# A change to a kernel

A Trainium2 kernel in raw Bass. Each change is traced through the code before it is run; then its result is given, and at the end why.

## The inputs

The reference program's inputs, by name, type and shape:

~~~text
x: float32 [8, 512, 256]
ctx_1024: float32 [8, 512, 256]
L0_attn_w_q: float32 [16, 64, 256]
L0_attn_w_k: float32 [16, 64, 256]
L0_attn_w_v: float32 [16, 64, 256]
L0_attn_w_o: float32 [1024, 256]
L0_xattn_Wq: float32 [256, 256]
L0_xattn_Wk: float32 [256, 256]
L0_xattn_Wv: float32 [256, 256]
L0_ffn_g1: float32 [256]
L0_ffn_g2: float32 [256]
L0_ffn_Wq: float32 [256, 256]
L0_ffn_Wkc: float32 [64, 256]
L0_ffn_Wvc: float32 [64, 256]
L0_ffn_Wo: float32 [256, 256]
L0_ffn_Wr: float32 [8, 256]
L0_ffn_expert_bias: float32 [8]
L0_ffn_sW1: float32 [256, 256]
L0_ffn_sW2: float32 [256, 256]
L0_ffn_sW3: float32 [256, 256]
L0_ffn_eW1: float32 [8, 256, 256]
L0_ffn_eW2: float32 [8, 256, 256]
L0_ffn_eW3: float32 [8, 256, 256]
~~~

## The kernel

This version passes the check below. Parts that the changes do not touch are left out, as marked.

~~~python
from contextlib import ExitStack
import numpy as np
import concourse.bass as bass
from concourse import mybir
F32 = mybir.dt.float32
F16 = mybir.dt.float16
BF16 = mybir.dt.bfloat16
ALU = mybir.AluOpType
ACT = mybir.ActivationFunctionType
AX = mybir.AxisListType
P = 128
T = 512
C = 256
CK = C // P
TT = T // P
WS = 16.0
LN_EPS = 1e-5
NEG = -1e30
def after(eng, sem, n):
    if n > 0:
        eng.wait_ge(sem, n)
class Names:
    def __init__(self, nc, mem, keep, prefix):
        self.nc, self.mem, self.keep, self.prefix = nc, mem, keep, prefix
    def sb(self, name, shape, dt):
        return self.mem.enter_context(self.nc.sbuf_tensor(f"{self.prefix}_{name}", shape, dt))
    def ps(self, name):
        return self.mem.enter_context(self.nc.psum_tensor(f"{self.prefix}_{name}", [P, T], F32))
    def sem(self, name):
        return self.keep.enter_context(self.nc.semaphore(f"{self.prefix}_{name}"))
def split_terms(w_hi, w_lo, x_hi, x_lo):
    return ((w_hi, x_hi), (w_lo, x_hi), (w_hi, x_lo))
class Consts:
    def __init__(self, nc, ctx):
        def sb(name, shape, dt):
            return ctx.enter_context(nc.sbuf_tensor(name, shape, dt))
# ... lines 37 to 42 left out
        self.ready = ctx.enter_context(nc.semaphore("consts_ready"))
# ... lines 44 to 52 left out
        eng.affine_select(out=self.mask_qk[:, :], in_=self.mask_qk[:, :], compare_op=ALU.is_ge, fill=NEG,
                          base=0, pattern=[[-1, P]], channel_multiplier=1).then_inc(self.ready, 1)
        eng.affine_select(out=self.mask_kq[:, :], in_=self.mask_kq[:, :], compare_op=ALU.is_ge, fill=NEG,
                          base=0, pattern=[[1, P]], channel_multiplier=-1).then_inc(self.ready, 1)
        eng.memset(self.neg_half[:, :], -0.5).then_inc(self.ready, 1)
def turned(eng, bank, x16, k):
    for kc in range(CK):
# ... lines 60 to 77 left out
    def load(self, eng, i):
        if i < len(self.chunks):
            after(eng, self.split_done, i + 1 - self.buffers)
            eng.dma_start(self.staged(i), self.chunks[i][0]).then_inc(self.landed[i % self.buffers], 16)
    def high(self, eng, i):
        _, hi, _, gain = self.chunks[i]
        eng.wait_ge(self.landed[i % self.buffers], 16 * (i // self.buffers + 1))
        eng.activation(hi, self.staged(i), ACT.Copy, scale=WS if gain is None else gain).then_inc(self.hi_done, 1)
    def low(self, eng, i):
        _, hi, lo, gain = self.chunks[i]
        eng.wait_ge(self.landed[i % self.buffers], 16 * (i // self.buffers + 1))
        eng.wait_ge(self.hi_done, i + 1)
        eng.scalar_tensor_tensor(out=lo, in0=self.staged(i), scalar=WS if gain is None else gain, in1=hi,
                                 op0=ALU.mult, op1=ALU.subtract).then_inc(self.split_done, 1)
def self_attention(nc, keep, mem, k, x_res, x_dram, wqk_dram, wv_dram, wo_dram, B):
    H, D = 16, 64
    GH = 4
# ... lines 95 to 99 left out
    sb, ps, sem = names.sb, names.ps, names.sem
# ... lines 101 to 132 left out
    RS = sb("RS", [P, T], F32)
    Y = sb("Y", [P, 2, T], F32)
# ... lines 135 to 137 left out
    pS = [ps("pS0"), ps("pS1")]
# ... lines 139 to 148 left out
    s_s, s_e, s_av = sem("scores"), sem("exp"), sem("av")
    s_ln, s_rc, s_y = sem("ln"), sem("recip"), sem("y")
    s_yh, s_yl = sem("yhi"), sem("ylo")
# ... lines 152 to 173 left out
        kc, at = SLOTS[sl][-1]
# ... lines 175 to 241 left out
        def weighted_values(u, i):
            j, sl = i // NS, i % NS
            eng.wait_ge(s_e, US * u + i + 1)
            if sl == 0:
                after(eng, s_y, GH * u + j - 1)
            if i == 0:
                eng.wait_ge(s_vout, 2 * u + 2)
            for kc, at in SLOTS[sl]:
                m = eng.matmul(pa[j % 2][:, P * kc:T], V[:, u % 2, kc, j, :], PR[:, i % 4, at:at + T - P * kc],
                               start=(kc == 0), stop=(kc == TT - 1))
            m.then_inc(s_av, 1)
# ... lines 253 to 360 left out
    def vector_program(eng):
# ... lines 362 to 421 left out
        for s in range(NU + 1):
# ... lines 423 to 428 left out
            for i in range(US):
# ... lines 430 to 440 left out
                first, rest = maxima_of(i)
# ... lines 442 to 524 left out
def cross_attention(nc, keep, mem, k, x_res, ctx_dram, scratch, wq_dram, wk_dram, wv_dram, B, spent):
    H, D = 16, 16
    GH = 4
    NG = H // GH
    NP = H // 2
# ... lines 530 to 535 left out
    sb, ps, sem = names.sb, names.ps, names.sem
# ... lines 537 to 559 left out
    YS = sb("YS", [P, T], F32)
# ... lines 561 to 565 left out
    pS = [ps("pS0"), ps("pS1")]
# ... lines 567 to 573 left out
    s_st, s_one = sem("stored"), sem("ones_placed")
# ... lines 575 to 578 left out
    s_s, s_e, s_av = sem("scores"), sem("exp"), sem("av")
# ... lines 580 to 614 left out
    def tensor_program(eng):
# ... lines 616 to 666 left out
        def scores(u, i):
# ... lines 668 to 676 left out
        def weighted_values(u, kc, half):
            b, g = u // NG, u % NG
            if half == 0:
                eng.wait_ge(s_e, SU * u + GH * (kc + 1))
                if kc == 0:
                    after(eng, s_ys, u)
                    eng.wait_ge(s_vo, 2 * b + 2)
            q = slice(half * HT, (half + 1) * HT)
            for j in range(GH):
                m = eng.matmul(pa[2 * D * j:2 * D * (j + 1), q], V[:, b % 2, kc, GH * g + j, :], PR[:, kc, j, q],
                               start=(kc == 0 and half == 0), stop=(kc == TT - 1), skip_group_check=True)
            if half == 1:
                m.then_inc(s_av, 1)
# ... lines 690 to 794 left out
    def scalar_program(eng):
# ... lines 796 to 818 left out
        def exponentials(u, i):
# ... lines 820 to 936 left out
    def gpsimd_program(eng):
# ... lines 938 to 950 left out
        def residual(u):
            b, g = u // NG, u % NG
            eng.wait_ge(s_ot, u + 1)
            xr = x_res[:, b * TT:(b + 1) * TT, g * GH * D:(g + 1) * GH * D]
# ... lines 955 to 1066 left out
def side_by_side(*threads):
    at = [next(t, None) for t in threads]
    while any(a is not None for a in at):
        n = min((a, i) for i, a in enumerate(at) if a is not None)[1]
# ... lines 1071 to 1078 stand in the diff
            for i, steps in enumerate(threads):
# ... lines 1080 to 1089 stand in the diff
                t = max(t, free.get(e, 0.0))
                self.at.setdefault((e, name), t)
                free[e] = t + us
                t += us + self.HOP
# ... lines 1094 to 1099 stand in the diff
    def enter_context(self, context):
        handle = self.stack.enter_context(context)
        self.handles.append(handle)
        return handle
class Group:
    def __init__(self, nc, n, first, count, ER):
        self.first, self.count = first, count
# ... lines 1107 to 1113 left out
        self.made = nc.dram_tensor(f"made{n}", [self.tiles * P, C], F32, kind="Internal").ap()
def moe_block(nc, keep, mem, k, x_res, out_dram, d, B):
    NE = 9
    ER = NE - 1
    n2 = max(1, B // 4)
    groups = [Group(nc, 0, 0, B - n2, ER), Group(nc, 1, B - n2, n2, ER)]
# ... lines 1120 to 1139 left out
def moe_attention(nc, keep, mem, k, x_res, d, B, groups, shared):
    H, D = 4, 64
    NE = 9
    ER = NE - 1
# ... lines 1144 to 1147 left out
    sb, ps, sem = names.sb, names.ps, names.sem
# ... lines 1149 to 1192 left out
    MR = sb("MR", [P, 2, 2, T], F16)
# ... lines 1194 to 1199 left out
    RS = sb("RS", [P, T], F32)
    Y = sb("Y", [P, 2, T], F32)
# ... lines 1202 to 1205 left out
    L, E = (sb(n, [P, TT, ER], F32) for n in ("L", "E"))
# ... lines 1207 to 1211 left out
    before = sb("before", [P, P], BF16)
    ones16 = sb("ones16", [P, P], BF16)
    RK = sb("RK", [P, TT, ER], F32)
# ... lines 1215 to 1232 left out
    pS = [ps("pS0"), ps("pS1")]
    pv, pu = ps("pv"), ps("pu")
# ... lines 1235 to 1237 left out
    s_m1, s_m2, s_m3, s_r1 = sem("m1"), sem("m2"), sem("m3"), sem("rms1")
    s_nhi, s_nlo, s_xt, s_xe = sem("nhi"), sem("nlo"), sem("xt"), sem("xe")
# ... lines 1240 to 1246 stand in the diff
    s_log, s_lm, s_rx, s_re, s_r = sem("logits"), sem("logits_max"), sem("router_in"), sem("router_exp"), sem("router_step")
    s_h1, s_th, s_a, s_h3, s_hh = sem("h1"), sem("tanh"), sem("a"), sem("h3"), sem("h")
    s_hhi, s_hlo, s_o, s_acc = sem("hhi"), sem("hlo"), sem("o"), sem("acc")
    s_hot, s_rk, s_rko, s_slot, s_idx = sem("hot"), sem("rank"), sem("rank_out"), sem("slots"), sem("sent_at")
# ... lines 1251 to 1253 left out
    TABLE_STEPS = 23
    def base_at(b):
        return b + (1 if b >= groups[1].first else 0)
    def group_of(b):
        return 1 if b >= groups[1].first else 0
    def group_end(b):
# ... lines 1260 to 1266 stand in the diff
                 (("NP2", b), [("NP1", b)] + of(("XR", b - 3), ("F3", b - 3)), [("POOL", 5.5)]),
                 (("N4", b), [("NP2", b)] + of(("XT", b - 1, 1)), [("ACT", 2.0), ("DVE", 1.2)])]
        front += [(("XT", b, h), [("N4", b)] + of(("NM", b - 1)), [("PE", 0.5), ("DVE", 0.7)]) for h in range(2)]
        front += [(("QK", b, 0), [("XT", b, 1)] + of(("S", b - 2, 7)), [("PE", 1.3), ("ACT", 0.6), ("DVE", 0.7)]),
                  (("QK", b, 1), [("XT", b, 1)], [("PE", 1.3), ("ACT", 0.6), ("DVE", 0.7)]),
                  (("QK", b, 2), [("QK", b, 0)], [("PE", 1.3), ("ACT", 0.6), ("DVE", 0.7)]),
                  (("V", b), [("QK", b, 1)] + of(("AV", b - 2, 7)), [("PE", 0.8), ("ACT", 0.4)])]
        front += [(("MX", b, i), [("MX", b, i - 1) if i else ("QK", b, 2), ("V", b)], [("PE", 0.3), ("DVE", 1.4)])
# ... lines 1275 to 1317 stand in the diff
        for b in range(B):
            yield from thread(b)
    def half(side):
        return slice(side * D, (side + 1) * D)
    def tensor_program(eng):
# ... lines 1323 to 1330 left out
        def front(b):
# ... lines 1332 to 1369 left out
            eng.transpose(pf[0][0:16, 0:P], NM[:, :], k.id32[:, :]).then_inc(s_nt, 1)
        def scores(b, i):
# ... lines 1372 to 1378 stand in the diff
                    r = half(side)
                    l, q = ((K[0][r, par, ks], Q[0][r, par, pair, :]), (K[1][r, par, ks], Q[0][r, par, pair, :]),
                            (K[0][r, par, ks], Q[1][r, par, pair, :]), (first_row[r, :], MR[r, par, pair, :]))[n]
                    if n == 0:
                        after(eng, s_e, 16 * b + 2 * i - 1 + side)
                    m = eng.matmul(pS[side][:, :], l, q, start=(n == 0), stop=(n == 3))
                    if n == 3:
                        m.then_inc(s_s, 1)
# ... lines 1387 to 1402 stand in the diff
        def all_scores(b):
            for i in range(8):
# ... lines 1405 to 1427 stand in the diff
            n = 0
            for kc in range(CK):
# ... lines 1430 to 1433 left out
        def back(b):
            for h in range(2):
                yield at("PE", "FT", b, h)
                eng.wait_ge((s_fhi, s_flo)[h], TT * (b + 1))
# ... lines 1438 to 1456 left out
            for h in range(2):
# ... lines 1458 to 1461 left out
                for tt in range(2):
                    t = 2 * h + tt
                    n = 0
                    for c in range(CK):
                        for l, r in split_terms(*(z[:, 0, c, :] for z in w2), *(z[:, c, t * P:(t + 1) * P] for z in H16)):
# ... lines 1467 to 1472 stand in the diff
            a = A16[:, :, :]
            eng.matmul(pb[1][:, 0:TT * ER], before[:, :], a.rearrange("p t e -> p (t e)"), start=True, stop=False,
# ... lines 1475 to 1480 left out
                m = eng.matmul(pb[1][:, TT * ER:(TT + 1) * ER], ones16[:, :], a[:, t, :], start=False, stop=(t == TT - 1),
                               skip_group_check=True)
# ... lines 1483 to 1489 stand in the diff
            eng.wait_ge(s_r1, b + 1)
            eng.wait_ge(s_xc, b + 1)
            after(eng, s_xt, 2 * b)
            for t in range(TT):
                eng.activation(n16[0][:, t, :], X[:, b % 3, t, :], ACT.Copy, scale=r1[:, t:t + 1]).then_inc(s_nhi, 1)
        def front(b):
# ... lines 1496 to 1505 left out
            eng.activation(V[:, b % 2, :, :], pf[1][:, 0:TT * D].rearrange("p (t d) -> p t d", t=TT), ACT.Copy,
                           scale=1 / WS).then_inc(s_vo, 1)
# ... lines 1508 to 1510 left out
            eng.activation(NMT[:, :], pf[0][0:16, 0:P], ACT.Copy).then_inc(s_ne, 1)
        def exponentials(b):
            for i in range(8):
                yield at("ACT", "S", b, i)
                for side in range(2):
                    eng.wait_ge(s_s, 16 * b + 2 * i + side + 1)
# ... lines 1517 to 1522 stand in the diff
                after(eng, s_y, 2 * b + pair)
                eng.activation(RS[:, :], pu[:, :], ACT.Ln).then_inc(s_ln, 1)
                eng.wait_ge(s_ln, 2 * b + pair + 1)
                eng.activation(RS[:, :], RS[:, :], ACT.Exp, scale=-1.0).then_inc(s_rc, 1)
                yield at("ACT", "YS", b, pair)
                eng.wait_ge(s_y, 2 * b + pair + 1)
                after(eng, s_wo, 2 * b)
                eng.activation(YT[0][:, pair, :], Y[:, pair, :], ACT.Copy).then_inc(s_yh, 1)
        def back(b):
# ... lines 1532 to 1539 left out
            for t in range(TT):
                eng.activation(N2[:, b % 2, t, 0, :], X[:, b % 3, t, :], ACT.Copy, scale=r2[:, t:t + 1]).then_inc(s_fhi, 1)
            for c in range(CK):
                yield at("ACT", "H1", b, c)
# ... lines 1544 to 1557 stand in the diff
        def splits():
            for n in range(ATT, NW):
                yield at("ACT", "SPLIT", n)
                weights.high(eng, n)
# ... lines 1562 to 1568 stand in the diff
            for t in range(TT):
# ... lines 1570 to 1583 left out
        def front(b):
# ... lines 1585 to 1595 left out
            for i in range(8):
                yield at("DVE", "MX", b, i)
                for side in range(2):
                    eng.wait_ge(s_mx, 16 * b + 2 * i + side + 1)
                    if i == 0 and side == 0:
# ... lines 1601 to 1617 stand in the diff
        def logits(b):
            eng.wait_ge(s_rt, b + 1)
            after(eng, s_re, 2 * b)
            eng.scalar_tensor_tensor(out=L[:, :, :], in0=pb[0][:, 0:TT * ER].rearrange("p (t e) -> p t e", t=TT),
                                     scalar=1 / WS, in1=bias[:, :].unsqueeze(1).to_broadcast([P, TT, ER]),
                                     op0=ALU.mult, op1=ALU.add).then_inc(s_log, 1)
            eng.wait_ge(s_log, b + 1)
            eng.tensor_reduce(M[:, :], L[:, :, :], AX.X, ALU.max).then_inc(s_lm, 1)
            eng.wait_ge(s_lm, b + 1)
            eng.tensor_tensor(L[:, :, :], L[:, :, :], wide(M[:, :]), ALU.subtract).then_inc(s_rx, 1)
        def route_softmax(b):
            eng.wait_ge(s_re, 2 * b + 1)
            eng.tensor_reduce(R[:, :], E[:, :, :], AX.X, ALU.add).then_inc(s_r, 1)
            eng.wait_ge(s_r, NR * b + 1)
            eng.reciprocal(R[:, :], R[:, :]).then_inc(s_r, 1)
            eng.wait_ge(s_r, NR * b + 2)
            eng.tensor_tensor(E[:, :, :], E[:, :, :], wide(R[:, :]), ALU.mult).then_inc(s_r, 1)
            eng.wait_ge(s_r, NR * b + 3)
        def route_top2(b):
            for t in range(TT):
                i = eng.max(M8[:, t, :], E[:, t, :])
            i.then_inc(s_r, 1)
            eng.wait_ge(s_r, NR * b + 4)
            for t in range(TT):
                i = eng.max_index(I8[:, t, :], M8[:, t, :], E[:, t, :])
            i.then_inc(s_r, 1)
            eng.tensor_tensor(M[:, :], M8[:, :, 1], M8[:, :, 0], ALU.subtract).then_inc(s_rx, 1)
            eng.wait_ge(s_r, NR * b + 5)
            eng.tensor_copy(IF[:, :, :], I8[:, :, 0:2]).then_inc(s_r, 1)
            eng.wait_ge(s_r, NR * b + 6)
            after(eng, s_rk, b)
            eng.tensor_tensor(hot[:, b, :, :, :], iota[:, :].unsqueeze(1).unsqueeze(1).to_broadcast([P, 2, TT, ER]),
                              IF[:, :, :].rearrange("p t n -> p n t").unsqueeze(3).to_broadcast([P, 2, TT, ER]),
                              ALU.is_equal).then_inc(s_hot, 1)
            eng.wait_ge(s_hot, 2 * b + 1)
            eng.tensor_tensor(A16[:, :, :], hot[:, b, 0, :, :], hot[:, b, 1, :, :], ALU.add).then_inc(s_hot, 1)
        def route_weights(b):
            eng.wait_ge(s_re, 2 * b + 2)
            eng.tensor_scalar(R[:, :], G[:, :], 1.0, WS, ALU.add, ALU.mult).then_inc(s_r, 1)
            eng.wait_ge(s_r, NR * b + 7)
            eng.reciprocal(weight[:, b, 0, :], R[:, :]).then_inc(s_r, 1)
            eng.wait_ge(s_r, NR * b + 8)
            eng.tensor_tensor(weight[:, b, 1, :], weight[:, b, 0, :], G[:, :], ALU.mult).then_inc(s_r, 1)
# ... lines 1661 to 1674 left out
        def table(n):
# ... lines 1676 to 1679 left out
            steps = TABLE_STEPS * n
# ... lines 1681 to 1721 left out
        def back(b):
            yield at("DVE", "F3", b)
            for t in range(TT):
                eng.wait_ge(s_fhi, TT * b + t + 1)
                eng.scalar_tensor_tensor(out=N2[:, b % 2, t, 1, :], in0=X[:, b % 3, t, :], scalar=r2[:, t:t + 1],
                                         in1=N2[:, b % 2, t, 0, :], op0=ALU.mult, op1=ALU.subtract).then_inc(s_flo, 1)
# ... lines 1728 to 1734 left out
            for c in range(CK):
                yield at("DVE", "H1", b, c)
# ... lines 1737 to 1754 stand in the diff
                eng.wait_ge(s_xr, b + 1)
# ... lines 1756 to 1761 stand in the diff
                yield at("DVE", "TB", b)
                table(group_end(b))
        def splits():
            for n in range(ATT, NW):
                yield at("DVE", "SPLIT", n)
                weights.low(eng, n)
        eng.memset(ones32[:, :], 1.0).then_inc(s_pre, 1)
        eng.memset(ones16[:, :], 1.0).then_inc(s_pre, 1)
        eng.memset(MR[:, :, :, :].rearrange("p a b t -> p (a b t)").bitcast(F32), 0.0).then_inc(s_pre, 1)
        eng.memset(shared["zero_rows"][:, :], 0.0).then_inc(s_pre, 1)
        eng.wait_ge(s_g, 32)
        eng.tensor_scalar(gw[:, :, :], gg[:, :, :], WS, None, ALU.mult).then_inc(s_gw, 1)
        eng.wait_ge(s_gw, 1)
        for n in range(ATT):
# ... lines 1776 to 1782 stand in the diff
            eng.wait_ge(s_ve, b + 1)
# ... lines 1784 to 1786 left out
            eng.tensor_tensor(m1[:, :], mv[:, :, 1], rs[:, :], ALU.mult).then_inc(s_m1, 1)
            eng.wait_ge(s_m1, b + 1)
            eng.tensor_tensor(m2[:, :], m1[:, :], rs[:, :], ALU.mult).then_inc(s_m2, 1)
# ... lines 1790 to 1800 left out
        def adds(b):
            for j in range(4):
                yield at("POOL", "AD", b, j)
                eng.wait_ge(s_av, 8 * b + 2 * j + 1)
# ... lines 1805 to 1811 stand in the diff
                eng.tensor_tensor(YT[1][:, pair, :], Y[:, pair, :], YT[0][:, pair, :], ALU.subtract).then_inc(s_yl, 1)
        def back(b):
            yield at("POOL", "NP3", b)
            eng.wait_ge(s_sq, TT * (b + 1))
            eng.tensor_scalar(ms[:, :], ssq[:, :], 1 / C, RMS_EPS, ALU.mult, ALU.add).then_inc(s_ms, 1)
# ... lines 1817 to 1820 left out
            xr = x_res[:, b * TT:(b + 1) * TT, :]
            eng.tensor_tensor(xr, xr, X[:, b % 3, :, :], ALU.add).then_inc(s_xr, 1)
            for c in range(CK):
# ... lines 1824 to 1834 stand in the diff
                                           in_=N2[:, b % 2, t, :, :].rearrange("p a c -> p (a c)"),
# ... lines 1836 to 1854 left out
        eng.affine_select(out=before[:, :], in_=before[:, :], compare_op=ALU.is_gt, fill=0.0, base=0,
                          pattern=[[1, P]], channel_multiplier=-1).then_inc(s_pre, 1)
        eng.wait_ge(s_pre, 14)
        eng.affine_select(out=upto[:, :, :], in_=upto[:, :, :], compare_op=ALU.is_ge, fill=0.0, base=0,
# ... lines 1859 to 1865 stand in the diff
        for i in range(weights.buffers):
            weights.load(eng, i)
# ... lines 1868 to 1874 left out
        def front(b):
# ... lines 1876 to 1888 left out
def moe_experts(nc, keep, mem, k, x_res, out_dram, B, groups, shared):
    NE = 9
    ER = NE - 1
    names = Names(nc, mem, keep, "e")
    sb, sem = names.sb, names.sem
    def banks(name, n):
# ... lines 1895 to 1901 stand in the diff
    H16 = [sb(f"H16_{n}", [P, 2, 2, C], F16) for n in ("hi", "lo")]
    ht = sb("ht", [P, 2, 2, 2, CK, P], F16)
    eo = sb("eo", [P, 2, 2, C], F32)
# ... lines 1905 to 1909 left out
    s_tail, s_ld = sem("tails"), [sem(f"loaded{n}") for n in range(XB)]
    s_xt, s_xe, s_h, s_th, s_a, s_hh = sem("xt"), sem("xe"), sem("h"), sem("tanh"), sem("a"), sem("hh")
    s_hi, s_lo, s_ht, s_he, s_o, s_eo = sem("hi"), sem("lo"), sem("ht"), sem("he"), sem("o"), sem("eo")
    s_st = [sem("stored0"), sem("stored1")]
    s_ga, s_cmb, s_out = [sem("gathered0"), sem("gathered1")], sem("combined"), sem("out")
    pairs = [(n, q) for n, g in enumerate(groups) for q in range(g.tiles // 2)]
    NP = len(pairs)
# ... lines 1917 to 1925 left out
    def row(n, what, j):
        o = (0, groups[n].tiles)[what] + j
        return shared["table"][n][0:1, o:o + 1]
    def tensor_program(eng):
        expert = {}
        def turn_rows(p):
            eng.wait_ge(s_ld[p % XB], 32 * (p // XB + 1))
            after(eng, s_xe, p)
            for h in range(2):
                for c in range(4):
# ... lines 1936 to 1953 stand in the diff
            eng.wait_ge(s_lo, p + 1)
# ... lines 1955 to 1961 left out
        def make(p):
            eng.wait_ge(s_he, p + 1)
            after(eng, s_eo, p - 1)
            for h in range(2):
                e = expert[p, h]
                i = 0
                for c in range(CK):
                    for x, ww in ((0, 0), (0, 1), (1, 0)):
                        m = eng.matmul(pO[p % 2][:, 0, h * C:(h + 1) * C], ht[:, p % 2, h, x, c, :],
# ... lines 1971 to 1976 stand in the diff
                hidden(p)
            if 1 <= p <= NP:
# ... lines 1979 to 1983 left out
    def scalar_program(eng):
# ... lines 1985 to 1989 left out
        def tanh(p):
            eng.wait_ge(s_h, p + 1)
            after(eng, s_lo, p - 1)
            eng.activation(TH[:, p % 2, :, :], pH[p % 2][:, :, 0:C], ACT.Tanh, scale=0.5 / WS).then_inc(s_th, 1)
        def high(p):
            eng.wait_ge(s_hh, p + 1)
            after(eng, s_ht, p - 1)
            eng.activation(H16[0][:, p % 2, :, :], TH[:, p % 2, :, :], ACT.Copy).then_inc(s_hi, 1)
        def made_out(p):
            n, q = pairs[p]
# ... lines 2000 to 2015 stand in the diff
            eng.scalar_tensor_tensor(out=TH[:, p % 2, :, :], in0=TH[:, p % 2, :, :], scalar=1.0, in1=pH[p % 2][:, :, 0:C],
                                     op0=ALU.add, op1=ALU.mult).then_inc(s_a, 1)
            eng.wait_ge(s_a, p + 1)
            eng.scalar_tensor_tensor(out=TH[:, p % 2, :, :], in0=pH[p % 2][:, :, C:2 * C], scalar=0.5 / WS ** 2,
                                     in1=TH[:, p % 2, :, :], op0=ALU.mult, op1=ALU.mult).then_inc(s_hh, 1)
# ... lines 2021 to 2065 left out
    def sync_program(eng):
# ... lines 2067 to 2073 left out
        def load(p):
            n, q = pairs[p]
            if p == firsts[n]:
                last = groups[n].first + groups[n].count - 1
                for b in (last - 1, last):
                    eng.wait_ge(s_sent[b % 2], 128 * (b // 2 + 1))
                eng.wait_ge(s_tail, 16 * (ER + 1) * 2)
            after(eng, s_xt, p - XB + 1)
# ... lines 2082 to 2104 stand in the diff
    with nc.Block() as block:
        block.sync(sync_program)
# ... lines 2107 to 2110 left out
def decoder_layer(nc, B, d, out):
    rows = "(n p) c -> p n c"
    scratch = nc.dram_tensor("q_k_parts", [4, C, T], F16, kind="Internal").ap()
    with ExitStack() as keep:
        k = Consts(nc, keep)
        x_res = keep.enter_context(nc.sbuf_tensor("x_res", [P, B * TT, C], F32))
# ... lines 2117 to 2124 left out
def kernel(**inputs):
# ... lines 2126 to 2136 left out
    B = a["x"].shape[0]
# ... lines 2138 to 2160 left out
~~~

## The check

Each version is built for the chip and then run in the instruction-level simulator with its race detector on. The run must end, and the outputs must be finite and agree with the reference within bounds. A version can fail by a data race, a semaphore race, a deadlock, NaN or inf, wrong values, a read of memory that it has not written, or a refusal by the build. The simulator fills memory that was never written with NaN and refuses most reads of bytes that still belong to an earlier tile. The race detector takes semaphore waits and drains, with what follows from them, as order. Queue order serves between TensorE's matmuls and transposes, except in the row-tile case below; on another engine it does not order a compute instruction's write after an earlier compute instruction's read, whatever the distance. It also counts as data races, when nothing orders them, two engines on one PSUM bank and 32-partition quadrant, reads included; two matmuls from different row tiles of one tiling mode into one bank and quadrant; and two Pool instructions in which different Q7 cores both read or both write the same 16 partitions, the cores being counted from each operand's start partition. A wait on an engine's compute instruction covers its earlier compute instructions. Most reads of SBUF or PSUM bytes last written under another tensor's name are refused, padding included.

## Change 1, to the kernel above

~~~diff
--- before.py
+++ after.py
@@ -1071,8 +1071,10 @@
         at[n] = next(threads[n], None)
 class Plan:
     HOP = 0.2
+    WEIGHT = 0.01
     def __init__(self, threads):
         self.at, ended, free = {}, {}, {}
+        behind = self.work_behind(threads)
         heads, begun = [0] * len(threads), [0.0] * len(threads)
         while True:
             ready = []
@@ -1080,10 +1082,11 @@
                 if heads[i] < len(steps):
                     name, before, passes = steps[heads[i]]
                     if all(n in ended for n in before):
-                        ready.append((max(begun[i], free.get(passes[0][0], 0.0), *(ended[n] for n in before)), i))
+                        t = max(begun[i], free.get(passes[0][0], 0.0), *(ended[n] for n in before))
+                        ready.append((t - self.WEIGHT * behind[name], t, i))
             if not ready:
                 break
-            t, i = min(ready)
+            _, t, i = min(ready)
             name, before, passes = threads[i][heads[i]]
             begun[i] = t
             for e, us in passes:
@@ -1094,6 +1097,26 @@
             ended[name] = t
             heads[i] += 1
         assert heads == [len(steps) for steps in threads]
+    def work_behind(self, threads):
+        own = {name: sum(us + self.HOP for _, us in passes) for steps in threads for name, _, passes in steps}
+        then = {name: [] for name in own}
+        for steps in threads:
+            for n, (name, before, _) in enumerate(steps):
+                for x in before:
+                    then[x].append((name, own[x]))
+                if n:
+                    then[steps[n - 1][0]].append((name, 0.0))
+        behind = {}
+        for first in own:
+            stack = [first]
+            while stack:
+                rest = [n for n, _ in then[stack[-1]] if n not in behind]
+                if rest:
+                    stack += rest
+                else:
+                    name = stack.pop()
+                    behind[name] = max([own[name]] + [behind[n] + us for n, us in then[name]])
+        return behind
 class Stage:
     def __init__(self, stack):
         self.stack, self.handles = stack, []
@@ -1240,7 +1263,7 @@
     s_qk, s_hi, s_lo, s_v, s_vo = sem("qk"), sem("hi"), sem("lo"), sem("v"), sem("v_out")
     s_mx, s_red, s_nt, s_ne, s_nd = sem("mx"), sem("red"), sem("nm_turned"), sem("nm_out"), sem("nm_placed")
     s_s, s_e, s_av, s_ln, s_rc, s_y = sem("scores"), sem("exp"), sem("av"), sem("ln"), sem("recip"), sem("y")
-    s_ad, s_pu = sem("exp_added"), sem("exp_sums")
+    s_ad, s_pu, s_pc = sem("exp_added"), sem("exp_sums"), sem("pair_copied")
     s_yh, s_yl, s_wo, s_x1 = sem("yhi"), sem("ylo"), sem("wo"), sem("x1")
     s_sq, s_ms, s_r2, s_fhi, s_flo, s_xr = (sem(n) for n in ("squares", "ms", "rms2", "fhi", "flo", "xres"))
     s_ft, s_fe, s_rt = sem("ft"), sem("fT"), sem("router")
@@ -1260,7 +1283,7 @@
         return next((n for n, g in enumerate(groups) if b == g.first + g.count - 1), None)
     def of(*names):
         return [n for n in names if n[1] >= 0]
-    norm, front, scores, values, back, splits = [], [], [], [], [], []
+    norm, front, scores, values, sums, back, route, splits = ([] for _ in range(8))
     for b in range(B):
         norm += [(("N1", b), of(("NP2", b - 1)), [("DVE", 2.6)]),
                  (("NP1", b), [("N1", b)], [("POOL", 2.9)]),
@@ -1275,43 +1298,43 @@
                   for i in range(8)]
         front += [(("NM", b), [("MX", b, 7)], [("PE", 0.4), ("ACT", 0.3)]),
                   (("MR", b), [("NM", b)] + of(("S", b - 2, 7)), [("SP", 2.6)])]
-        scores += [(("S", b, i), [("S", b, i - 1), *([("PU", b, i // 2 - 2)] if i >= 4 else of(("PU", b - 1, i // 2 + 2)))]
-                    if i else [("MR", b), *of(("WO", b - 1, 1))], [("PE", 0.95), ("ACT", 1.25)]) for i in range(8)]
+        scores += [(("S", b, i), [("S", b, i - 1) if i else ("MR", b), *of(("S", b - 1, 7)),
+                                  *(of(("PU", b - 1, i // 2 + 2)) if i < 4 else [("PU", b, i // 2 - 2)])],
+                    [("PE", 0.95), ("ACT", 1.25)]) for i in range(8)]
         for pair in range(2):
-            for j in (2 * pair, 2 * pair + 1):
-                for i in (2 * j, 2 * j + 1):
-                    values += [(("AV", b, i), [("S", b, i)] + of(("NORM", b - 1 + pair, 1 - pair)), [("PE", 0.95)])]
-            for j in (2 * pair, 2 * pair + 1):
-                values += [(("PU", b, j), [("AD", b, j)], [("PE", 0.95)])]
-            values += [(("NORM", b, pair), [("PU", b, 2 * pair + 1)], [("ACT", 3.8), ("DVE", 0.7)]),
-                       (("YS", b, pair), [("NORM", b, pair)], [("ACT", 0.65), ("POOL", 1.2)])]
-        values += [(("WO", b, h), [("YS", b, 1), ("S", b, 7)], [("PE", 1.3), ("DVE", 0.7)]) for h in range(2)]
+            values += [(("AV", b, i), [("S", b, i)] + ([("PC", b)] if pair else of(("WO", b - 1, 0))), [("PE", 0.95)])
+                       for i in range(TT * pair, TT * (pair + 1))]
+            if pair == 0:
+                values += [(("PC", b), [("AV", b, TT - 1)] + of(("YS", b - 1, 0)), [("ACT", 0.6)])]
+            sums += [(("PU", b, j), [("AD", b, j)] + ([("NORM", b, 0)] if pair else of(("WO", b - 1, 1))), [("PE", 0.95)])
+                     for j in (2 * pair, 2 * pair + 1)]
+            sums += [(("NORM", b, pair), [("PU", b, 2 * pair + 1)] + [("AV", b, 7) if pair else ("PC", b)], [("ACT", 3.8), ("DVE", 0.7)]),
+                     (("YS", b, pair), [("NORM", b, pair)], [("ACT", 0.65), ("POOL", 1.2)])]
+        sums += [(("WO", b, h), [("YS", b, 1)], [("PE", 1.3), ("DVE", 0.7)]) for h in range(2)]
         back += [(("F1", b), [("WO", b, 1)], [("ACT", 2.4)]),
                  (("NP3", b), [("F1", b)], [("POOL", 1.4)]),
-                 (("F3", b), [("NP3", b)] + of(("SC", b - 2)), [("ACT", 2.0), ("DVE", 1.2)]),
+                 (("F3", b), [("NP3", b)] + of(("SC", b - 2, TT - 1)), [("ACT", 2.0), ("DVE", 1.2)]),
                  (("XR", b), [("NP3", b)], [("POOL", 2.4)]),
                  (("FT", b, 0), [("F3", b)] + of(("O", b - 1, 1)), [("PE", 0.5), ("DVE", 0.7)]),
                  (("FT", b, 1), [("F3", b)] + of(("RK", b - 1)), [("PE", 0.5), ("DVE", 0.7)]),
                  (("RT", b), [("FT", b, 0), ("FT", b, 1)], [("PE", 0.6), ("DVE", 0.8)]),
                  (("H1", b, 0), [("FT", b, 1), ("SPLIT", SHARED - 1)], [("PE", 1.3), ("ACT", 0.6), ("DVE", 0.7)]),
-                 (("H1", b, 1), [("RT", b)], [("PE", 1.3), ("ACT", 0.6), ("DVE", 0.7)]),
-                 (("R1", b), [("RT", b)], [("ACT", 0.3), ("DVE", 1.0)]),
-                 (("H3", b, 0), [("H1", b, 0)], [("PE", 1.3), ("DVE", 0.7), ("ACT", 0.65), ("POOL", 1.2)]),
-                 (("H3", b, 1), [("H1", b, 1)], [("PE", 1.3), ("DVE", 0.7), ("ACT", 0.65), ("POOL", 1.2)]),
-                 (("R2", b), [("R1", b)] + of(("RK", b - 1)), [("DVE", 4.0)]),
-                 (("R3", b), [("R2", b)], [("ACT", 0.3), ("DVE", 0.7)]),
-                 (("O", b, 0), [("H3", b, 0), ("H3", b, 1), ("XR", b)], [("PE", 1.3), ("DVE", 0.7)]),
-                 (("O", b, 1), [("H3", b, 0), ("H3", b, 1), ("XR", b)], [("PE", 1.3), ("DVE", 0.7)]),
-                 (("RK", b), [("R2", b), ("O", b, 0)], [("PE", 0.4), ("DVE", 1.5)]),
-                 (("SC", b), [("RK", b), ("F3", b)], [("POOL", 8.5)])]
+                 (("H1", b, 1), [("RT", b)], [("PE", 1.3), ("ACT", 0.6), ("DVE", 0.7)])]
+        back += [(("H3", b, c), [("H1", b, c)], [("PE", 1.3), ("DVE", 0.7), ("ACT", 0.65), ("POOL", 1.2)]) for c in range(CK)]
+        back += [(("O", b, h), [("H3", b, 0), ("H3", b, 1), ("XR", b)], [("PE", 1.3), ("DVE", 0.7)]) for h in range(2)]
+        route += [(("R1", b), [("RT", b)], [("ACT", 0.3), ("DVE", 1.0)]),
+                  (("R2", b), [("R1", b)] + of(("RK", b - 1)), [("DVE", 4.0)]),
+                  (("R3", b), [("R2", b)], [("ACT", 0.3), ("DVE", 0.7)]),
+                  (("RK", b), [("R2", b), ("O", b, 0)], [("PE", 0.4), ("DVE", 1.5)])]
+        route += [(("SC", b, t), [("RK", b), ("F3", b)], [("POOL", 2.1)]) for t in range(TT)]
         if group_end(b) is not None:
-            back += [(("TB", b), [("RK", b)], [("DVE", 9.0)])]
+            route += [(("TB", b), [("RK", b)], [("DVE", 9.0)])]
     adds = [(("AD", b, j), [("AV", b, 2 * j), ("S", b, 2 * j + 1)], [("POOL", 2.4)]) for b in range(B) for j in range(4)]
     for n in range(ATT, NW):
         late = n - SHARED
         behind = ("MX", 0, min(n - ATT, 7)) if late < 0 else ("S", min(1 + late // 3, B - 1), 2 * (late % 3))
         splits += [(("SPLIT", n), [behind], [("ACT", 1.2), ("DVE", 1.25)])]
-    plan = Plan([back, values, adds, scores, front, norm, splits])
+    plan = Plan([back, route, sums, values, adds, scores, front, norm, splits])
     def at(engine, *name):
         return plan.at[engine, name]
     def over(thread):
@@ -1372,7 +1395,6 @@
             pair, kc, par = i // TT, i % TT, b % 2
             if i == 0:
                 eng.wait_ge(s_nd, 32 * (b + 1))
-                after(eng, s_x1, 2 * b)
             ks = slice(kc * P, (kc + 1) * P)
             for n in range(4):
                 for side in range(2):
@@ -1387,16 +1409,20 @@
         def weighted_values(b, i):
             pair, kc, par = i // TT, i % TT, b % 2
             eng.wait_ge(s_e, 16 * b + 2 * i + 2)
-            if kc == 0:
+            if i == 0:
                 eng.wait_ge(s_vo, b + 1)
-                after(eng, s_y, 2 * b + pair)
+                after(eng, s_x1, 2 * b - 1)
+            elif i == TT:
+                eng.wait_ge(s_pc, b + 1)
             for side in range(2):
                 m = eng.matmul(pv[half(side), :], V[:, par, kc, :], PR[:, i % 4, side, :], start=(kc == 0), stop=(kc == TT - 1))
             m.then_inc(s_av, 1)
-        def sums(b, j):
+        def exp_sums(b, j):
             eng.wait_ge(s_ad, 4 * b + j + 1)
-            if j % 2 == 0:
-                after(eng, s_ln, 2 * b + j // 2)
+            if j == 0:
+                after(eng, s_x1, 2 * b)
+            elif j == 2:
+                eng.wait_ge(s_ln, 2 * b + 1)
             for side in range(2):
                 m = eng.matmul(pu[half(side), :], ones32[:, :], PR[:, 2 * j % 4, side, :], start=(j % 2 == 0), stop=(j % 2 == 1))
             m.then_inc(s_pu, 1)
@@ -1405,23 +1431,23 @@
                 yield at("PE", "S", b, i)
                 scores(b, i)
         def values(b):
-            for pair in range(2):
-                for i in range(TT * pair, TT * (pair + 1)):
-                    yield at("PE", "AV", b, i)
-                    weighted_values(b, i)
-                for j in (2 * pair, 2 * pair + 1):
-                    yield at("PE", "PU", b, j)
-                    sums(b, j)
+            for i in range(8):
+                yield at("PE", "AV", b, i)
+                weighted_values(b, i)
+        def sums(b):
+            for j in range(4):
+                yield at("PE", "PU", b, j)
+                exp_sums(b, j)
             for h in range(2):
                 yield at("PE", "WO", b, h)
-                eng.wait_ge(s_e, 16 * (b + 1))
+                eng.wait_ge(s_y, 2 * b + 2)
                 eng.wait_ge(s_yl, 2 * b + 2)
                 for tt in range(2):
                     t = 2 * h + tt
                     n = 0
                     for pr in range(2):
                         for l, r in split_terms(*(z[:, pr, :] for z in w["wo"]), *(z[:, pr, t * P:(t + 1) * P] for z in YT)):
-                            m = eng.matmul(pS[h][:, tt * C:(tt + 1) * C], r, l, start=(n == 0), stop=(n == 5))
+                            m = eng.matmul((pv, pu)[h][:, tt * C:(tt + 1) * C], r, l, start=(n == 0), stop=(n == 5))
                             n += 1
                 m.then_inc(s_wo, 1)
         def up_half(out, c, o, signal):
@@ -1467,6 +1493,7 @@
                             m = eng.matmul(pb[1 - h][:, tt * C:(tt + 1) * C], r, l, start=(n == 0), stop=(n == 5))
                             n += 1
                 m.then_inc(s_o, 1)
+        def route(b):
             yield at("PE", "RK", b)
             eng.wait_ge(s_hot, 2 * b + 2)
             eng.wait_ge(s_acc, 2 * b + 1)
@@ -1483,7 +1510,7 @@
             m.then_inc(s_rk, 1)
         eng.wait_ge(s_pre, NPRE)
         eng.wait_ge(weights.split_done, ATT)
-        side_by_side(over(back), over(values), over(all_scores), over(front))
+        side_by_side(over(back), over(route), over(sums), over(values), over(all_scores), over(front))
     def scalar_program(eng):
         def norm(b):
             yield at("ACT", "N4", b)
@@ -1517,6 +1544,11 @@
                     after(eng, s_pu, 4 * b + i // 2 - 1)
                     eng.activation(PR[:, i % 4, side, :], pS[side][:, :], ACT.Exp, scale=SCALE).then_inc(s_e, 1)
         def values(b):
+            yield at("ACT", "PC", b)
+            eng.wait_ge(s_av, 8 * b + TT)
+            after(eng, s_yl, 2 * b)
+            eng.activation(Y[:, 0, :], pv[:, :], ACT.Copy).then_inc(s_pc, 1)
+        def sums(b):
             for pair in range(2):
                 yield at("ACT", "NORM", b, pair)
                 eng.wait_ge(s_pu, 4 * b + 2 * (pair + 1))
@@ -1544,14 +1576,15 @@
                 eng.wait_ge(s_h1, 2 * b + c + 1)
                 after(eng, s_hlo, 2 * b)
                 eng.activation(TH[:, c, :], pb[1 - c][:, :], ACT.Tanh, scale=0.5 / WS).then_inc(s_th, 1)
-            yield at("ACT", "R1", b)
-            eng.wait_ge(s_rx, 2 * b + 1)
-            eng.activation(E[:, :, :], L[:, :, :], ACT.Exp).then_inc(s_re, 1)
             for c in range(CK):
                 yield at("ACT", "H3", b, c)
                 eng.wait_ge(s_hh, 2 * b + c + 1)
                 after(eng, s_o, 2 * b)
                 eng.activation(H16[0][:, c, :], TH[:, c, :], ACT.Copy).then_inc(s_hhi, 1)
+        def route(b):
+            yield at("ACT", "R1", b)
+            eng.wait_ge(s_rx, 2 * b + 1)
+            eng.activation(E[:, :, :], L[:, :, :], ACT.Exp).then_inc(s_re, 1)
             yield at("ACT", "R3", b)
             eng.wait_ge(s_rx, 2 * b + 2)
             eng.activation(G[:, :], M[:, :], ACT.Exp).then_inc(s_re, 1)
@@ -1562,7 +1595,7 @@
         eng.wait_ge(s_gw, 1)
         for n in range(ATT):
             weights.high(eng, n)
-        side_by_side(over(back), over(values), over(exponentials), over(front), over(norm), splits())
+        side_by_side(over(back), over(route), over(sums), over(values), over(exponentials), over(front), over(norm), splits())
     def vector_program(eng):
         def norm(b):
             yield at("DVE", "N1", b)
@@ -1601,17 +1634,22 @@
                         after(eng, s_nt, b)
                     c = side * 2 * TT + i
                     eng.tensor_reduce(NM[:, c:c + 1], pf[side][:, :], AX.X, ALU.max, negate=True).then_inc(s_red, 1)
-        def values(b):
+        def sums(b):
             for pair in range(2):
                 yield at("DVE", "NORM", b, pair)
                 eng.wait_ge(s_rc, 2 * b + pair + 1)
-                after(eng, s_yl, 2 * b)
-                eng.tensor_tensor(Y[:, pair, :], pv[:, :], RS[:, :], ALU.mult).then_inc(s_y, 1)
+                if pair == 0:
+                    eng.wait_ge(s_pc, b + 1)
+                    eng.tensor_tensor(Y[:, 0, :], Y[:, 0, :], RS[:, :], ALU.mult).then_inc(s_y, 1)
+                else:
+                    eng.wait_ge(s_av, 8 * (b + 1))
+                    after(eng, s_yl, 2 * b)
+                    eng.tensor_tensor(Y[:, 1, :], pv[:, :], RS[:, :], ALU.mult).then_inc(s_y, 1)
             for h in range(2):
                 yield at("DVE", "WO", b, h)
                 eng.wait_ge(s_wo, 2 * b + h + 1)
                 xr = X[:, b % 3, 2 * h:2 * h + 2, :]
-                eng.scalar_tensor_tensor(out=xr, in0=pS[h][:, :].rearrange("p (t c) -> p t c", t=2), scalar=1 / WS,
+                eng.scalar_tensor_tensor(out=xr, in0=(pv, pu)[h][:, :].rearrange("p (t c) -> p t c", t=2), scalar=1 / WS,
                                          in1=xr, op0=ALU.mult, op1=ALU.add).then_inc(s_x1, 1)
         def wide(x):
             return x.unsqueeze(2).to_broadcast([P, TT, ER])
@@ -1737,18 +1775,12 @@
                 eng.wait_ge(s_th, 2 * b + c + 1)
                 eng.scalar_tensor_tensor(out=TH[:, c, :], in0=TH[:, c, :], scalar=1.0, in1=pb[1 - c][:, :], op0=ALU.add,
                                          op1=ALU.mult).then_inc(s_a, 1)
-            yield at("DVE", "R1", b)
-            route_softmax(b)
             for c in range(CK):
                 yield at("DVE", "H3", b, c)
                 eng.wait_ge(s_h3, 2 * b + c + 1)
                 eng.wait_ge(s_a, 2 * b + c + 1)
                 eng.scalar_tensor_tensor(out=TH[:, c, :], in0=pb[1 - c][:, :], scalar=0.5 / WS ** 2, in1=TH[:, c, :],
                                          op0=ALU.mult, op1=ALU.mult).then_inc(s_hh, 1)
-            yield at("DVE", "R2", b)
-            route_top2(b)
-            yield at("DVE", "R3", b)
-            route_weights(b)
             for h in range(2):
                 yield at("DVE", "O", b, h)
                 eng.wait_ge(s_o, 2 * b + h + 1)
@@ -1756,6 +1788,13 @@
                 xr = x_res[:, b * TT + 2 * h:b * TT + 2 * h + 2, :]
                 eng.scalar_tensor_tensor(out=xr, in0=pb[1 - h][:, :].rearrange("p (t c) -> p t c", t=2), scalar=1 / WS,
                                          in1=xr, op0=ALU.mult, op1=ALU.add).then_inc(s_acc, 1)
+        def route(b):
+            yield at("DVE", "R1", b)
+            route_softmax(b)
+            yield at("DVE", "R2", b)
+            route_top2(b)
+            yield at("DVE", "R3", b)
+            route_weights(b)
             yield at("DVE", "RK", b)
             ranks(b)
             if group_end(b) is not None:
@@ -1776,7 +1815,7 @@
             weights.low(eng, n)
         eng.wait_ge(s_pre, NPRE)
         eng.wait_ge(s_bias, 16)
-        side_by_side(over(back), over(values), over(front), over(norm), splits())
+        side_by_side(over(back), over(route), over(sums), over(front), over(norm), splits())
     def gpsimd_program(eng):
         def norm(b):
             yield at("POOL", "NP1", b)
@@ -1805,7 +1844,7 @@
                 eng.wait_ge(s_e, 16 * b + 4 * j + 4)
                 both = PR[:, 2 * j % 4, :, :]
                 eng.tensor_tensor(both, both, PR[:, (2 * j + 1) % 4, :, :], ALU.add).then_inc(s_ad, 1)
-        def values(b):
+        def sums(b):
             for pair in range(2):
                 yield at("POOL", "YS", b, pair)
                 eng.wait_ge(s_yh, 2 * b + pair + 1)
@@ -1824,11 +1863,13 @@
                 yield at("POOL", "H3", b, c)
                 eng.wait_ge(s_hhi, 2 * b + c + 1)
                 eng.tensor_tensor(H16[1][:, c, :], TH[:, c, :], H16[0][:, c, :], ALU.subtract).then_inc(s_hlo, 1)
-            yield at("POOL", "SC", b)
+        def route(b):
             g = group_of(b)
-            eng.wait_ge(s_idx, b + 1)
-            eng.wait_ge(s_flo, TT * (b + 1))
             for t in range(TT):
+                yield at("POOL", "SC", b, t)
+                if t == 0:
+                    eng.wait_ge(s_idx, b + 1)
+                    eng.wait_ge(s_flo, TT * (b + 1))
                 for n in range(2):
                     eng.indirect_dma_start(out=groups[g].sent[:, :],
                                            out_offset=bass.IndirectOffsetOnAxis(ap=sent_at[:, b % 2, n, t:t + 1], axis=0),
@@ -1859,7 +1900,7 @@
                           pattern=[[1, ER], [-1, ER]], channel_multiplier=0).then_inc(s_pre, 1)
         eng.wait_ge(s_pre, 15)
         eng.sem_inc(s_pre, 1)
-        side_by_side(over(back), over(values), over(adds), over(norm))
+        side_by_side(over(back), over(route), over(sums), over(adds), over(norm))
     def sync_program(eng):
         eng.dma_start(gg[:, 0, :], d["g1"]).then_inc(s_g, 16)
         eng.dma_start(gg[:, 1, :], d["g2"]).then_inc(s_g, 16)
@@ -1895,7 +1936,7 @@
         return mem.enter_context(nc.psum_tensor(f"e_{name}", [P, n, T], F32))
     w13, w2, weight, made_at = shared["w13"], shared["w2"], shared["weight"], shared["made_at"]
     s_sent = shared["sent"]
-    XB, GB, GS = 3, 8, 4
+    XB, GB, GS = 4, 8, 4
     xr = sb("xr", [P, XB, 2, 2 * C], F16)
     xt = sb("xt", [P, 2, 2, 2, CK, P], F16)
     TH = sb("TH", [P, 2, 2, C], F32)
@@ -1936,18 +1977,23 @@
                     o = (h * 4 + c) * P
                     m = eng.transpose(pX[:, 0, :].bitcast(F16)[:, o:o + P], xr[:, p % XB, h, c * P:(c + 1) * P], k.id16[:, :])
             m.then_inc(s_xt, 1)
+        def expert_of(p, h):
+            if p < NP:
+                n, q = pairs[p]
+                expert[p, h] = eng.value_load(row(n, 0, 2 * q + h), min_val=0, max_val=ER - 1) + 1
         def hidden(p):
-            n, q = pairs[p]
             eng.wait_ge(s_xe, p + 1)
             after(eng, s_hh, p - 1)
             for h in range(2):
-                e = expert[p, h] = eng.value_load(row(n, 0, 2 * q + h), min_val=0, max_val=ER - 1) + 1
+                e = expert[p, h]
                 i = 0
                 for kc in range(CK):
                     for x, ww in ((0, 0), (0, 1), (1, 0)):
                         m = eng.matmul(pH[p % 2][:, h, :], xt[:, p % 2, h, x, kc, :],
                                        w13[ww][:, kc, bass.ds(e, 1), :].rearrange("p a f -> p (a f)"), start=(i == 0), stop=(i == 5))
                         i += 1
+                        if i == 3:
+                            expert_of(p + 1, h)
             m.then_inc(s_h, 1)
         def turn_hidden(p):
             eng.wait_ge(s_hi, p + 1)
@@ -1971,6 +2017,8 @@
                                        w2[ww][:, bass.ds(e, 1), c, :].rearrange("p a f -> p (a f)"), start=(i == 0), stop=(i == 5))
                         i += 1
             m.then_inc(s_o, 1)
+        for h in range(2):
+            expert_of(0, h)
         turn_rows(0)
         for p in range(NP + 2):
             if p < NP:
@@ -2000,16 +2048,24 @@
             eng.wait_ge(s_o, p + 1)
             after(eng, s_st[p % 2], 16 * (p // 2))
             eng.activation(eo[:, p % 2, :, :].rearrange("p h c -> p (h c)"), pO[p % 2][:, 0, :], ACT.Copy).then_inc(s_eo, 1)
+        def store(p):
+            n, q = pairs[p]
+            eng.wait_ge(s_eo, p + 1)
+            eng.dma_start(groups[n].made[2 * q * P:2 * (q + 1) * P, :].rearrange("(h p) c -> p h c", p=P),
+                          eo[:, p % 2, :, :]).then_inc(s_st[p % 2], 16)
         rows_out(0)
         for p in range(NP + 2):
             if p < NP:
                 tanh(p)
+            if p >= 3:
+                store(p - 3)
             if p + 1 < NP:
                 rows_out(p + 1)
             if p < NP:
                 high(p)
             if p >= 2:
                 made_out(p - 2)
+        store(NP - 1)
     def vector_program(eng):
         def activate(p):
             eng.wait_ge(s_th, p + 1)
@@ -2082,23 +2138,14 @@
             for h in range(2):
                 r = eng.value_load(row(n, 1, 2 * q + h), min_val=0, max_val=groups[n].dump)
                 eng.dma_start(xr[:, p % XB, h, :], groups[n].sent[bass.ds(r, P), :]).then_inc(s_ld[p % XB], 16)
-        def store(p):
-            n, q = pairs[p]
-            eng.wait_ge(s_eo, p + 1)
-            eng.dma_start(groups[n].made[2 * q * P:2 * (q + 1) * P, :].rearrange("(h p) c -> p h c", p=P),
-                          eo[:, p % 2, :, :]).then_inc(s_st[p % 2], 16)
         def store_out(b):
             eng.wait_ge(s_cmb, 2 * TT * (b + 1))
             eng.dma_start(out_dram[:, b * TT:(b + 1) * TT, :], x_res[:, b * TT:(b + 1) * TT, :]).then_inc(s_out, 16)
         eng.wait_ge(shared["tabled"], 2)
         tails(0)
         tails(1)
-        for p in range(XB):
+        for p in range(NP):
             load(p)
-        for p in range(NP):
-            if p + XB < NP:
-                load(p + XB)
-            store(p)
         for b in range(B):
             store_out(b)
         eng.wait_ge(s_out, 16 * B)
~~~

### Trace

**Step 1. Hunks, in order.**
- Plan: picks by `t - WEIGHT * behind[name]`; new `work_behind`.
- New semaphore `s_pc`; eight lists with new `sums` and `route`; changed edges of S, AV, PU, NORM, WO, F3 and SC; new PC; `Plan([back, route, sums, values, ...])`.
- PE: `scores` loses its `s_x1` wait; AV and PU waits change; WO writes `(pv, pu)[h]` and not `pS[h]`; RK becomes its own thread.
- ACT: PC copies `pv` to `Y[:, 0, :]`; R1 and R3 move to `route`.
- DVE: NORM pair 0 multiplies `Y[:, 0, :]` in place; WO reads `pv`/`pu`; routing moves.
- POOL: SC yields per `t`.
- Experts: `XB` 4; `expert_of` loads indices early; stores move from SP to ACT; SP's loop over the pairs only loads, and the output stores follow.

**Step 2. Does the new Plan finish, and does its order suit every engine?** Each new start takes `max(..., free[...])`, so each engine's list grows in pick order, and a name is picked only after its `before` names. The program order is then an extension of the edges. `then[x]` needs every `x` to be a name: WO(b-1,0), YS(b-1,0), PC(b) and SC(b-2,3) all exist. The DFS ends if there is no cycle. In `sums` the chain is PU0, PU1, NORM0, YS0, PU2, PU3, NORM1, YS1, WO. S4 needs PU0; AV4 needs S4 and PC; PC needs AV3; AV(b+1,0) needs WO(b,0). All point forward. Eight names meet `range(8)`.

**Step 3. Does any real wait lack an edge?** PC waits `after(eng, s_yl, 2 * b)`, which is YS(b-1,1); the path is PC, AV(b,3), WO(b-1,0), YS(b-1,1). `logits(b)` waits `s_re` 2b, hence R3(b-1); the path is RT(b), FT(b,1), RK(b-1), which follows R3(b-1) in its thread. `hot` waits `s_rk` b, covered by the edge R2(b) to RK(b-1). RK waits `s_acc` 2b+1, covered by O(b,0). No cycle over the printed waits.

**Step 4. `pv` by hand.** b=0: AV0 to AV3 write with no wait on an earlier use of `pv`. PC waits `s_av` 4; AV4 waits `s_pc` 1; the DVE multiply of pair 1 waits `s_av` 8. WO h=0 waits `s_y` 2, so both readers are done. b=1: AV0 waits `s_x1` 2*1-1 = 1, the first WO read. Middle b=3: `s_x1` 5, after 2 per earlier batch, again the first half of batch 2. No two engines meet in the bank.

**Step 5. `pu`.** PU0 waits `s_x1` 2b, the second WO read. PU2 waits `s_ln` 2b+1, the Ln that read pair 0. WO h=1 overwrites after `s_y` 2b+2, behind `s_rc`, behind the second Ln. DVE reads `pv` while PE fills `pu`: separate banks. The `start` of `tt=1` clears bits after the `tt=0` group has ended; the Trainium skill says `first_mm` clears bits and not data, so the finished half survives.

**Step 6. Waits lost from `scores` and WO.** `pS` no longer holds WO output, so `s_x1` has nothing to guard there; `after(eng, s_e, 16 * b + 2 * i - 1 + side)` still orders the exp read. For b=1, i=0 it asks 15 and 16, the last two exps of batch 0.

**Step 7. `Y` and `YT`.** PC overwrites `Y[:, 0, :]` after `s_yl` 2b, when POOL has read both pairs; `s_yl` follows `s_yh`, so ACT's read is covered as well. The in-place multiply waits `s_pc` b+1. Pair 1 keeps its `s_yl` wait. `YT[0]` keeps `s_wo` 2b. ACT may read PSUM and write fp32 SBUF, so PC is legal.

**Step 8. `PR`: can exp(2j+5) overwrite slot (2j+1)%4 while AV(2j+1) still reads it?** The exp waits `s_pu` 4b+j+1 and its own `s_s`. AD waits only `s_av` 8b+2j+1, which is AV(2j). Formerly both AVs stood before PU in one thread; now PE order rests on the plan. PU(j) becomes ready only after AV(2j) ends and AD takes 2.4 + 0.2 on POOL, whereas AV(2j+1) needs only S(2j+1), which AD needs too. So AV(2j+1) is ready at least about 2.6 us sooner. On `behind`: AV3 leads to PC and NORM0, PU1 only to NORM0; AV7 and PU3 both lead to NORM1. Losing its place to PU(j) would take 2.6 us of preferred PE work, and a race would need S(2j+5) also overtaking it. Not proved by a semaphore, but the planned order favours the safe side.

**Step 9. Routing.** `E`, `R`, `G` and `M` keep one DVE thread and one ACT thread. ACT rewrites `G` after `s_rx` 2b+2, a DVE instruction behind the earlier batch's `G` reads. `pb[1]` is taken by RK after `s_acc` 2b+1; FT(b+1,1) has an edge to RK(b), its own wait being among left-out lines. SC takes its waits at t=0, ahead of t=1 to 3 in the same POOL thread.

**Step 10. Expert stores.** ACT makes p at trip p+2 and stores it at trip p+3. Trip 3 stores 0 after `s_eo` 1. made_out(2), at trip 4, waits `s_st[0]` 16. The last trip NP+1 stores NP-2, then `store(NP - 1)` follows. Every pair is stored once; an ACT-issued DMA is HWDGE in the Trainium skill.

**Step 11. `XB = 4`.** Growth is 2*512*2 = 2048 bytes per partition plus a semaphore. load(4) waits `s_xt` 1, the read of slot 0; turn_rows(4) waits `s_ld[0]` 64. Consistent; the space total cannot be formed.

**Step 12. Is the table ready for `expert_of(0, h)`?** Formerly PE's first `value_load` stood behind `s_xe` 1, itself behind SP's `wait_ge(shared["tabled"], 2)`. Now it stands before `turn_rows(0)`, with no printed wait in front. The table is written on DVE in the attention part. Whether ending its block orders DVE before PE's next program is in left-out lines or block behaviour not shown. `with nc.Block() as block:` makes this a block of its own, and buffers from `mem` suggest ordering between blocks, so a race is possible, not established. Later calls, `expert_of(p + 1, h)`, sit after `s_xe` p+1; p+1 = NP is skipped; make(p) uses stored values.

**Step 13. Weighing.** No certain fault follows. The riskiest access is the early table read; next is the `PR` order that rests on the plan. For `pv`, `after(eng, s_x1, 2 * b - 1)`, `s_pc` and `s_y` close the reuse; for `pu`, `s_x1` 2b, `s_ln` and `s_y` do. The forecast is a pass, with a data race as the likeliest alternative.

Verdict before the run: it passes the check (chance of passing: 70 in 100).

### Result

The version passed the check.

## Why change 1 passed

A near version failed with a data race:

~~~text
PsumBankConflict: PSUM bank conflict (core 0): DVE READ(f_pv) and the earlier PE WRITE(f_pv) both use PSUM bank 4, partitions 0-31, and nothing orders them: the earlier instruction is PE instruction #8849 and engine DVE is only synchronized with PE instructions through #8848.
Prior Instruction I-24621 :  PE Matmult wait:S[f_exp]>=32 out=[dt.float32@f_pv_set:[[512, 64], [1, 512]]] in=[dt.float32@f_PR_set+3072:[[4096, 128], [1, 512]], dt.float32@f_V_set+448:[[512, 128], [1, 64]]] start_tensor_calc=False stop_tensor_calc=True tile_size=(128, 64) tile_position=(0, 0) 
[cut]
~~~

From that version to this one (the hunks that bear on the fault; 8 others are left out):

~~~diff
--- before.py
+++ after.py
@@ -1309,5 +1309,5 @@
             sums += [(("PU", b, j), [("AD", b, j)] + ([("NORM", b, 0)] if pair else of(("WO", b - 1, 1))), [("PE", 0.95)])
                      for j in (2 * pair, 2 * pair + 1)]
-            sums += [(("NORM", b, pair), [("PU", b, 2 * pair + 1)] + ([] if pair else [("PC", b)]), [("ACT", 3.8), ("DVE", 0.7)]),
+            sums += [(("NORM", b, pair), [("PU", b, 2 * pair + 1)] + [("AV", b, 7) if pair else ("PC", b)], [("ACT", 3.8), ("DVE", 0.7)]),
                      (("YS", b, pair), [("NORM", b, pair)], [("ACT", 0.65), ("POOL", 1.2)])]
         sums += [(("WO", b, h), [("YS", b, 1)], [("PE", 1.3), ("DVE", 0.7)]) for h in range(2)]
@@ -1643,4 +1643,5 @@
                     eng.tensor_tensor(Y[:, 0, :], Y[:, 0, :], RS[:, :], ALU.mult).then_inc(s_y, 1)
                 else:
+                    eng.wait_ge(s_av, 8 * (b + 1))
                     after(eng, s_yl, 2 * b)
                     eng.tensor_tensor(Y[:, 1, :], pv[:, :], RS[:, :], ALU.mult).then_inc(s_y, 1)
~~~

The easiest place to break is the pair 1 multiply, `eng.tensor_tensor(Y[:, 1, :], pv[:, :], RS[:, :], ALU.mult)`. Before the change, `values` issued AV and PU on PE in one fixed order. The wait chain `s_rc`, `s_ln`, `s_pu` then covered AV as well, since a wait on an engine's compute instruction covers its earlier compute instructions. The change splits `sums` from `values`, so the plan may put PU(b,3) before AV(b,7), and the chain no longer reaches AV(b,7).

`eng.wait_ge(s_av, 8 * (b + 1))` restores the order directly. The matching plan edge `("AV", b, 7) if pair` keeps the planned program orders consistent with that wait.

The near version lacks both lines. Its message names a PE write to `f_pv` with `wait:S[f_exp]>=32`. As 16b + 2i + 2 = 32, that is AV(1,7). DVE is synchronized only through #8848 while the matmul is #8849, so PU(1,3) must have been issued ahead of it. The printed part of the message cuts off the DVE read instruction. The repair puts its wait in front of the pair 1 multiply, and the other printed DVE read of `pv`, in WO, waits `s_wo`, which stands behind that multiply through `s_y`. The checker's rule is two engines on one PSUM bank and quadrant with no order. The Trainium skill reports the same overlap as a `PSUM_COLLISION` error on trn2.

The trace in hindsight. Step 4 decided it with "the DVE multiply of pair 1 waits `s_av` 8". It did not say that `s_pu` had covered this read before the split.

Step 8 is false in "AD waits only `s_av` 8b+2j+1": the code also has `eng.wait_ge(s_e, 16 * b + 4 * j + 4)`. It is also false in "PU1 only to NORM0": S(b,6) and S(b,7) have the edge `("PU", b, i // 2 - 2)`, which is PU(b,1). Its concern was sound: the near run shows PU issued ahead of AV(1,7) when the plan edge is missing. No semaphore orders AV(2j+1) before the `PR` rewrite whatever the plan: the waits on `s_pu` and `s_s` cover it only if the plan issues it ahead of PU(j) or S(2j+5) on PE, and the pass settles only that order here.

Step 12 rested on left-out lines about the end of the attention block; the pass settles that doubt for the checker. Step 3 covered only the printed waits, and step 9 rested partly on a wait not printed. Step 9 is false in giving `M` one DVE thread: `logits`, which belongs to RT in `back`, also writes and reads `M`, while `route_top2` now runs in `route`. The `s_re` waits still order the two.

To carry over. When one engine's instruction thread is split into separately scheduled threads, list each consumer whose wait on a later instruction also covered earlier ones, and check that it now waits for its own producer's semaphore, or that the planned order still issues that producer ahead of the instruction waited for.
